# A change to a kernel

A Trainium2 kernel in raw Bass. Each change is traced through the code before it is run; then its result is given, and at the end why.

## The inputs

The reference program's inputs, by name, type and shape:

~~~text
x: float32 [8, 512, 1024]
ctx_2048: float32 [8, 512, 1024]
g_xattn: float32 [1]
g_ffn: float32 [1]
L0_xattn_time_decay: float32 [1024]
L0_xattn_time_first: float32 [1024]
L0_ffn_conv_w: float32 [1024, 2]
L0_ffn_Wq: float32 [1024, 512]
L0_ffn_Wk: float32 [1024, 512]
L0_ffn_Wv: float32 [1024, 1024]
L0_ffn_Wg: float32 [1024, 1024]
L0_ffn_router_w: float32 [16, 64, 2]
L0_ffn_Wout: float32 [1024, 1024]
~~~

## The kernel

This version passes the check below. Parts that the changes do not touch are left out, as marked.

~~~python
from contextlib import ExitStack
import concourse.bass as bass
from concourse import mybir
F32 = mybir.dt.float32
I32 = mybir.dt.int32
F16 = mybir.dt.float16
BF16 = mybir.dt.bfloat16
ALU = mybir.AluOpType
ACT = mybir.ActivationFunctionType
AX_X = mybir.AxisListType.X
P = 128
NB = 8
TT = P // NB
SEG = TT + 1
C = 1024
KC = C // P
SQ = 32
CB = C // SQ
BB = SQ // TT
HALF = C // 2
H = 16
DK = 32
DV = 64
BLK = 32
NBLK = P // BLK
HG = 4
NG = H // HG
EPS = 1e-5
SHIFT = 40.0
U_MAX = 87.0
TINY = 1e-30
LN_BOUND = float(C) ** 0.5
HEAD_BOUND = float(DV) ** 0.5
W_TOP = 2.0 ** 14
H_TOP = 2.0 ** 15
LN2 = 0.6931471805599453
SEED_SLOPE = -LN2 / 2.0 ** 23
SEED_BIAS = 127.0 * LN2 - 0.0298
G_TOP = 2.0 ** 14
UNITS = ("q", "k", "v0", "v1", "g0", "g1", "o0", "o1")
UQ, UK, UV, UG, UO = 0, 1, 2, 4, 6
def flamingo_layer(nc, x, ctxt, g_xattn, g_ffn, decay_cols, first_cols, conv_cols, w_q, w_k, w_v, w_g,
                   router, w_out, identity, causal, cos_rows, sin_rows, count_rows, head_rows, out):
    T = x.shape[1]
    N = T // TT
    LOOPED = (N - 4) // 4 * 4
    w_src = [w_q, w_k, w_v[:, 0:HALF], w_v[:, HALF:C], w_g[:, 0:HALF], w_g[:, HALF:C],
             w_out[:, 0:HALF], w_out[:, HALF:C]]
    with ExitStack() as ctx:
        def sb(name, shape, dt=F32):
            return ctx.enter_context(nc.sbuf_tensor(name, shape, dt))
        def bank(name):
            return ctx.enter_context(nc.psum_tensor(name, [P, HALF], F32))
        def sem(name):
            return ctx.enter_context(nc.semaphore(name))
        NU = len(UNITS)
        UW = KC * HALF
        big = sb("big", [P, 2 * UW * NU + 4 * UW], F16)
        def hi_of(u):
            return big[:, 2 * UW * u:2 * UW * u + UW]
        def lo_of(u):
            return big[:, 2 * UW * u + UW:2 * UW * (u + 1)]
        def stage_of(u):
            return big[:, 2 * UW * u + UW:2 * UW * (u + 1) + UW].bitcast(F32)
        work = big[:, 2 * UW * NU:].bitcast(F32)
        x_ring = sb("x_ring", [P, 4, C])
# ... lines 67 to 70 left out
        fa = sb("fa", [P, C])
        fb = sb("fb", [P, C])
        h_hi = sb("h_hi", [P, C], F16)
        h_lo = sb("h_lo", [P, C], F16)
        sg = work[:, 0:C]
        o_sb = work[:, C:2 * C]
        v = work[:, 2 * C:3 * C]
        route = work[:, 3 * C:3 * C + HALF // 2].bitcast(BF16)
        reach = work[:, 3 * C + HALF // 2:3 * C + HALF // 2 + P // 2].bitcast(BF16)
        fold = work[:, 3 * C + HALF // 2 + P // 2:3 * C + HALF // 2 + P // 2 + BLK]
        turn = work[:, 3 * C + HALF:4 * C]
        to_batch = turn[:, 0:P]
        w_route = turn[:, P:2 * P]
        q_sb = work[:, 4 * C:4 * C + HALF]
        k_sb = work[:, 4 * C + HALF:5 * C]
        rot_q = work[:, 5 * C:5 * C + HALF]
        rot_k = work[:, 5 * C + HALF:6 * C]
        probs, same_m = rot_q, rot_k
        g_split = work[:, 6 * C:7 * C].bitcast(F16)
        gt_hi, gt_lo = g_split[:, 0:C], g_split[:, C:2 * C]
        squares = work[:, 6 * C:7 * C]
        tmp = work[:, 7 * C:8 * C]
        sink = work[:, 4 * C:6 * C].bitcast(BF16)
        ones = work[:, 6 * C:6 * C + P]
        diag = (work[:, 6 * C + P:6 * C + 2 * P], work[:, 6 * C + 2 * P:6 * C + 3 * P])
        w_mean = work[:, 6 * C + 3 * P:6 * C + 3 * P + KC * H // 2]
        routed = (x_ring[:, 3, :], tmp)
        ident = sb("ident", [P, P])
        causal_m = sb("causal_m", [P, P])
        cos2 = sb("cos2", [P, DK])
        sin2 = sb("sin2", [P, DK])
        cnt_c = sb("cnt_c", [P, 1])
        small = sb("small", [P, 373])
        at = [0]
        def col(n):
            at[0] += n
            return small[:, at[0] - n:at[0]]
        dk = col(CB)
        eu = col(CB)
        cw0, cw1 = col(KC), col(KC)
        mx = col(len(UNITS) + 1)
        sw = col(len(UNITS) + 1)
# ... lines 113 to 125 left out
        sgn = col(H)
        pr = col(H)
        coef = col(H)
        ctmp = col(H)
        ossq = col(H)
        ftmp = col(H)
        fac = col(H)
        gmx = col(1)
        grc = col(1)
        gsc = col(1)
        usc = col(2)
        seed_b, minus_one, half_c = col(1), col(1), col(1)
        carry_b = sb("carry_b", [P, CB * BB])
        carry_a = sb("carry_a", [P, CB * BB])
        ps_t = (bank("ps_t0"), bank("ps_t1"))
        ps_g = (bank("ps_g0"), bank("ps_g1"))
        ps_s = (bank("ps_s0"), bank("ps_s1"))
        ps_o = (bank("ps_o0"), bank("ps_o1"))
        ps_sc = ps_t + ps_s
        s_const, s_w = sem("const_loaded"), [sem(f"weight_loaded{n}") for n in range(NU)]
        s_x, s_vl, s_store = sem("x_loaded"), sem("v_loaded"), sem("out_stored")
        s_max, s_wsum, s_diag, s_row, s_wall, s_wsc, s_whi, s_wlo = (sem(n) for n in
            ("max_done", "wsum_done", "bound_diag", "bound_row", "wbound_all", "wscale_done", "whi_done", "wlo_done"))
        s_router, s_base = sem("router_loaded"), sem("base_done")
# ... lines 150 to 161 left out
        s_seed, s_near, s_nr, s_cor, s_poly = (sem(n) for n in
            ("den_seeded", "den_near_one", "num_seeded", "num_corrected", "poly_done"))
        s_bn2, s_ag2, s_rs2, s_nb2, s_xn = (sem(n) for n in
            ("bn2", "aggr2", "rstd2", "nbias2", "xn_done"))
        s_z, s_z2, s_pre, s_h, s_hhi, s_hlo = (sem(n) for n in
            ("conv_now", "conv_past", "conv_done", "h_done", "h_hi_done", "h_lo_done"))
        s_q, s_k, s_vc = sem("q_copied"), sem("k_copied"), sem("v_copied")
        s_r1q, s_r1k, s_rq, s_rk = sem("rot_q_part"), sem("rot_k_part"), sem("rot_q"), sem("rot_k")
        s_qt, s_kt = sem("qt_copied"), sem("kt_copied")
        s_dl = sem("route_logits")
        s_wprod, s_wroute, s_wmean, s_wcentred = (sem(n) for n in
            ("w_times_router", "w_route_done", "w_mean_done", "w_centred"))
        s_sgp, s_sgn, s_th, s_pr, s_cum, s_cf = (sem(n) for n in
            ("sign_part", "sign_done", "tanh_done", "prob_done", "cum_done", "coef_done"))
        s_sm = sem("dve_small")
        s_p, s_route, s_rt, s_same = (sem(n) for n in
            ("probs_done", "route_signs", "route_matmul", "same_route"))
        s_gmt = sem("gate_max_by_batch")
        s_tcc = sem("tables_copied")
# ... lines 181 to 189 left out
        def wait_lo(eng, u):
            eng.wait_ge(s_wlo, 2 * (u + 1))
        seg_rows = seg[:, :].rearrange("p (s t) -> p s t", t=SEG)
        def cbt(ap):
            return ap.rearrange("p (c b t) -> p c b t", c=CB, b=BB)
        def per_chunk(cols, lo, hi, n):
            return cols[:, lo:hi].rearrange("p (c o) -> p c o", o=1).to_broadcast([P, hi - lo, n])
        def per_head(cols, lo, hi, n):
            return cols[:, lo:hi].rearrange("p (h o) -> p h o", o=1).to_broadcast([P, hi - lo, n])
        def by_time(ap):
            return ap.rearrange("p (b t) -> p t b", t=TT)
        def by_batch(ap):
            return ap.rearrange("p (t b) -> p b t", b=NB)
        def as_is(ap):
            return ap
        def by_head(ap, d):
            return ap.rearrange("p (h d) -> p h d", d=d)
        def after(eng, s, value):
            if not isinstance(value, int) or value > 0:
                eng.wait_ge(s, value)
        def opening(i):
            return isinstance(i, int) and i == 0
        def pipeline(eng, step):
            step(0, 0, True, True, True, False, False)
            step(1, 1, True, True, True, True, False)
            with eng.Fori(2, LOOPED - 1, 4) as i:
                for r in range(4):
                    step(i + r, (2 + r) % 4, True, True, True, True, True)
            for i in range(LOOPED + 2, N - 2):
                step(i, i % 4, True, True, True, True, True)
            step(N - 2, (N - 2) % 4, True, True, False, True, True)
            step(N - 1, (N - 1) % 4, True, False, False, True, True)
            step(N, N % 4, False, False, False, True, True)
            step(N + 1, (N + 1) % 4, False, False, False, False, True)
        def rotate(eng, E, i, half_of_tmp, src, dst, parts, done):
            scratch = tmp[:, half_of_tmp * HALF:(half_of_tmp + 1) * HALF]
            s4 = src.rearrange("p (h s d) -> p h s d", h=H, s=2)
            t4 = scratch.rearrange("p (h s d) -> p h s d", h=H, s=2)
            half = DK // 2
            E.tensor_tensor(by_head(dst, DK), by_head(src, DK),
                            cos2[:, :].rearrange("p (o d) -> p o d", o=1).to_broadcast([P, H, DK]), ALU.mult)\
             .then_inc(parts, 1)
            for s in range(2):
                E.tensor_tensor(t4[:, :, s, :], s4[:, :, 1 - s, :],
                                sin2[:, s * half:(s + 1) * half].rearrange("p (o d) -> p o d", o=1)
                                .to_broadcast([P, H, half]), ALU.mult).then_inc(parts, 1)
            eng.wait_ge(parts, 3 * (i + 1))
            E.tensor_tensor(dst, dst, scratch, ALU.add).then_inc(done, 1)
        @block.sync
        def _(sp):
            def load_x(j, slot):
                sp.dma_start(x_ring[:, slot, :], x[:, bass.ds(j * TT, TT), :]).then_inc(s_x, 16)
            def load_v(j):
                sp.dma_start(vx[:, :], ctxt[:, bass.ds(j * TT, TT), :]).then_inc(s_vl, 16)
            def load_unit(u):
                sp.dma_start(stage_of(u).rearrange("p (k n) -> p k n", k=KC),
                             w_src[u].rearrange("(k p) n -> p k n", p=P)).then_inc(s_w[u], 16)
# ... lines 247 to 267 left out
            def step(i, slot, main, nxt, nxt2, prev, prev2):
                if prev2:
                    after(sp, s_fin, 2 * (i - 1))
                    sp.dma_start(out[:, bass.ds((i - 2) * TT, TT), :], x_ring[:, (slot + 2) % 4, :])\
                      .then_inc(s_store, 16)
                if nxt2:
                    after(sp, s_store, 16 * (i - 1))
                    sp.wait_ge(s_x, 16 * (i + 2))
                    load_x(i + 2, (slot + 2) % 4)
                    after(sp, s_xnp, 2 * (i + 2))
                    load_v(i + 2)
# ... lines 279 to 281 left out
        def _(pe):
            def transposes(dst, src, s, order):
                for n in range(4):
                    last = nc.tensor.transpose(order(dst[:, n * P:(n + 1) * P]), src[:, n * P:(n + 1) * P], ident[:, :])
                last.then_inc(s, 1)
            def project(dst, a_hi, a_lo, u, s, part=None, before_last=None):
                chunks = range(KC) if part is None else range(part * KC // 2, (part + 1) * KC // 2)
                for kc in chunks:
                    hi, lo = (a[:, kc * P:(kc + 1) * P] for a in (a_hi, a_lo))
                    nc.tensor.matmul(dst[:, :], hi, hi_of(u)[:, kc * HALF:(kc + 1) * HALF], start=(kc == 0), stop=False)
                    nc.tensor.matmul(dst[:, :], hi, lo_of(u)[:, kc * HALF:(kc + 1) * HALF], start=False, stop=False)
                    if before_last is not None and kc == KC - 1:
                        before_last()
                    last = nc.tensor.matmul(dst[:, :], lo, hi_of(u)[:, kc * HALF:(kc + 1) * HALF], start=False, stop=(kc == KC - 1))
                if part != 0:
                    last.then_inc(s, 1)
            def unit_ready(i, u):
                if opening(i):
                    pe.wait_ge(s_whi, 2 * (u + 1))
                    wait_lo(pe, u)
            def step(i, slot, main, nxt, nxt2, prev, prev2):
                n, p = i + 1, i - 1
                if main:
                    if not opening(i):
                        route_logits(i)
                    unit_ready(i, UQ)
                    bank_free(i, 0, prev2)
                    after(pe, s_hlo, 2 * i + 1)
                    project(ps_g[0], h_hi, h_lo, UQ, s_qp, 0)
                    after(pe, s_hlo, 2 * (i + 1))
                    project(ps_g[0], h_hi, h_lo, UQ, s_qp, 1)
                if prev:
                    gate_max_turn(p)
                if main:
                    unit_ready(i, UK)
                    bank_free(i, 1, prev2)
                    project(ps_g[1], h_hi, h_lo, UK, s_kp)
                    if opening(i):
                        for r in range(5, 9):
                            bound_row(r)
                        pe.wait_ge(s_wroute, 8)
                        route_logits(i)
                    sign_sums(i)
                    unit_ready(i, UV)
                    after(pe, s_q, i + 1)
                    project(ps_g[0], h_hi, h_lo, UV, s_vp)
                    after(pe, s_rq, i + 1)
                    transposes(ps_t[0], rot_q, s_qtp, as_is)
                    unit_ready(i, UV + 1)
                    after(pe, s_k, i + 1)
                    project(ps_g[1], h_hi, h_lo, UV + 1, s_vp)
                    after(pe, s_sgn, i + 1)
                    after(pe, s_th, 2 * i + 1)
                    after(pe, s_rk, i + 1)
                    transposes(ps_t[1], rot_k, s_ktp, as_is)
                    same_route(i)
# ... lines 338 to 366 left out
                        if g == 0 and nxt:
                            xn_transposes(n, main)
                        if main:
                            values(i, g)
            def bank_free(i, g, prev2):
                if prev2:
                    after(pe, s_fin, 2 * (i - 2) + g + 1)
                else:
                    after(pe, s_sg, 2 * (i - 1) + g + 1)
            def route_logits(i):
                after(pe, s_h, i + 1)
                for kc in range(KC):
                    last = nc.tensor.matmul(ps_t[1][:, 0:H], fa[:, kc * P:(kc + 1) * P], w_route[:, kc * H:(kc + 1) * H],
                                            start=(kc == 0), stop=(kc == KC - 1))
                last.then_inc(s_dl, 1)
            def gate_max_turn(p):
                after(pe, s_gm2, p + 1)
                after(pe, s_p, 4 * (p + 1))
                nc.tensor.matmul(ps_s[1][:, H:H + 1], to_batch, gmx, start=True, stop=True).then_inc(s_gmt, 1)
            def sign_sums(i):
                after(pe, s_sgn, i + 1)
                after(pe, s_us, i)
                after(pe, s_p, 4 * i)
                nc.tensor.matmul(ps_s[1][:, 0:H], causal_m[:, :], sgn, start=True, stop=True).then_inc(s_cump, 1)
            def same_route(i):
                after(pe, s_route, i + 1)
                after(pe, s_cum, i + 1)
                nc.tensor.matmul(ps_s[1][:, :], reach, route, start=True, stop=True).then_inc(s_rt, 1)
            def xn_transposes(n, main):
                for g in range(2):
                    after(pe, s_xn, 2 * n + g + 1)
                    if main:
                        after(pe, s_p, 4 * (n - 1) + g + 1)
                    transposes(ps_t[g], vx[:, g * HALF:(g + 1) * HALF], s_xnp, by_batch)
            def scores_ready(i):
                after(pe, s_qt, i + 1)
                after(pe, s_kt, i + 1)
                after(pe, s_p, 4 * i)
                after(pe, s_same, i + 1)
            def scores(i):
                for g in range(NG):
                    for n in range(NBLK):
                        for h in range(HG):
                            dims = slice(h * DK, (h + 1) * DK)
                            tokens = slice(g * P + n * BLK, g * P + (n + 1) * BLK)
                            last = nc.tensor.matmul(ps_sc[h][n * BLK:(n + 1) * BLK, g * BLK:(g + 1) * BLK],
                                                    k_sb[dims, tokens], q_sb[dims, tokens], start=True, stop=True)
                last.then_inc(s_sp, 1)
            def values_ready(i, g):
                after(pe, s_p, 4 * (i + 1))
                after(pe, s_vc, 2 * i + g + 1)
                after(pe, s_gtlo, 2 * (i - 1) + g + 1)
                after(pe, s_gthi, 2 * (i - 1) + g + 1)
            def values(i, g):
                for h in range(8 * g, 8 * g + 8):
                    for n in range(NBLK):
                        rows = slice(n * BLK, (n + 1) * BLK)
                        last = nc.tensor.matmul(ps_o[g][rows, (h - 8 * g) * DV:(h - 8 * g + 1) * DV],
                                                probs[rows, h * BLK:(h + 1) * BLK], v[rows, h * DV:(h + 1) * DV],
                                                start=True, stop=True)
                last.then_inc(s_op, 1)
            def bound_row(n):
                pe.wait_ge(s_diag, n + 1)
                nc.tensor.matmul(ps_s[n % 2][:, 0:P], ones, diag[n % 2], start=True, stop=True).then_inc(s_row, 1)
            def rows_by_time(src, width, count):
                pe.wait_ge(s_tc, count)
                nc.tensor.transpose(ps_t[0][0:width, 0:P], src, ident[:, :]).then_inc(s_tp, 1)
                pe.wait_ge(s_tc, count + 1)
                nc.tensor.transpose(ps_t[1][:, 0:width], turn[0:width, 0:P], ident[0:width, 0:width])\
                  .then_inc(s_tp, 1)
# ... lines 437 to 450 left out
        def _(act):
            A = nc.scalar.activation
# ... lines 453 to 462 left out
            def bound_unit(u):
                act.wait_ge(s_w[u], 16)
                after(act, s_wsum, u)
                A(sink, stage_of(u), ACT.Abs, accum_out=mx[:, u:u + 1]).then_inc(s_wsum, 1)
            def split_unit(u):
                act.wait_ge(s_wsc, u + 1)
                if u > 0:
                    wait_lo(act, u - 1)
                if u in (UV, UV + 1):
                    act.wait_ge(s_wcentred, u - UV + 1)
                for part in (slice(0, UW // 2), slice(UW // 2, UW)):
                    A(hi_of(u)[:, part], stage_of(u)[:, part], ACT.Copy, scale=sw[:, u:u + 1]).then_inc(s_whi, 1)
            def exp_k(j, slot):
                act.wait_ge(s_nb1, j + 1)
                after(act, s_ekt, 2 * j)
                after(act, s_ev, j)
                after(act, s_y, j)
                for g in range(2):
                    part = slice(g * HALF, (g + 1) * HALF)
                    A(ek[:, part], x_ring[:, slot, part], ACT.Exp, scale=rs1, bias=nb1).then_inc(s_e, 1)
            def seed(n):
                act.wait_ge(s_den, n + 1)
                act.wait_ge(s_ekt, 2 * (n + 1))
                act.wait_ge(s_ev, n + 1)
                A(ek[:, :], fa[:, :].bitcast(I32), ACT.Exp, scale=SEED_SLOPE, bias=seed_b).then_inc(s_seed, 1)
            def polynomial(n):
                act.wait_ge(s_near, n + 1)
                act.wait_ge(s_nr, n + 1)
                A(ek[:, :], fa[:, :], ACT.Square, bias=minus_one).then_inc(s_poly, 1)
                act.wait_ge(s_poly, 2 * n + 1)
                A(ek[:, :], ek[:, :], ACT.Square, bias=half_c).then_inc(s_poly, 1)
            def step(i, slot, main, nxt, nxt2, prev, prev2):
                n, p = i + 1, i - 1
                if prev:
                    after(act, s_up, 2 * p)
                    for g in range(2):
                        after(act, s_op, 2 * p + g + 1)
                        A(squares[:, g * HALF:(g + 1) * HALF], ps_o[g][:, :], ACT.Square).then_inc(s_sq, 1)
                if main:
                    act.wait_ge(s_qp, i + 1)
                    after(act, s_sp, i)
                    A(q_sb, ps_g[0][:, :], ACT.Silu, scale=inv[:, UQ:UQ + 1]).then_inc(s_q, 1)
                    if not opening(i):
                        route_prob(i)
                    act.wait_ge(s_kp, i + 1)
                    A(k_sb, ps_g[1][:, :], ACT.Copy, scale=inv[:, UK:UK + 1]).then_inc(s_k, 1)
                    if opening(i):
                        route_prob(i)
                if nxt:
                    seed(n)
                if main:
                    if opening(i):
                        split_unit(4)
                    copy_v(i, 0)
                    if opening(i):
                        split_unit(5)
                    act.wait_ge(s_qtp, i + 1)
                    A(q_sb, ps_t[0][:, :], ACT.Copy).then_inc(s_qt, 1)
                    copy_v(i, 1)
                    if opening(i):
                        split_unit(6)
                    act.wait_ge(s_ktp, i + 1)
                    A(k_sb, ps_t[1][:, :], ACT.Copy).then_inc(s_kt, 1)
                if nxt:
                    polynomial(n)
                if main:
                    if opening(i):
                        split_unit(7)
                        wait_lo(act, UO + 1)
                    silu_gate(i, 0)
                if prev:
                    for g in range(2):
                        act.wait_ge(s_gtp, 2 * p + g + 1)
                        act.wait_ge(s_ss, p + 1)
                        A(gt_hi[:, g * HALF:(g + 1) * HALF], ps_o[g][:, :], ACT.Copy).then_inc(s_gthi, 1)
                if main:
                    silu_gate(i, 1)
                if nxt:
                    normed_x(n, (slot + 1) % 4)
                    silu_h(n)
                    split_h(n, 0)
                    split_h(n, 1)
                if nxt2:
                    exp_k(i + 2, (slot + 2) % 4)
            def route_prob(i):
                act.wait_ge(s_sgp, i + 1)
                after(act, s_cf, i)
                A(pr, ps_t[1][:, 0:H], ACT.Abs).then_inc(s_th, 1)
                act.wait_ge(s_th, 2 * i + 1)
                A(pr, pr, ACT.Tanh, scale=0.5).then_inc(s_th, 1)
            def normed_x(n, slot):
                act.wait_ge(s_nb2, n + 1)
                act.wait_ge(s_evt, 2 * (n + 1))
                for g in range(2):
                    part = slice(g * HALF, (g + 1) * HALF)
                    A(vx[:, part], x_ring[:, slot, part], ACT.Identity, scale=rs2, bias=nb2).then_inc(s_xn, 1)
            def silu_h(n):
                act.wait_ge(s_pre, n + 1)
                A(fa[:, :], fa[:, :], ACT.Silu).then_inc(s_h, 1)
            def split_h(n, g):
                act.wait_ge(s_h, n + 1)
                after(act, s_gp, 2 * n)
                A(h_hi[:, g * HALF:(g + 1) * HALF], fa[:, g * HALF:(g + 1) * HALF], ACT.Copy,
                  scale=sw[:, len(UNITS):len(UNITS) + 1]).then_inc(s_hhi, 1)
            def silu_gate(i, g):
                act.wait_ge(s_gp, 2 * i + g + 1)
                after(act, s_gt, 2 * i)
                after(act, s_gm, i)
                A(sg[:, g * HALF:(g + 1) * HALF], ps_g[g][:, :], ACT.Silu,
                  scale=inv[:, UG + g:UG + g + 1]).then_inc(s_sg, 1)
            def copy_v(i, g):
                act.wait_ge(s_vp, 2 * i + g + 1)
                after(act, s_op, 2 * i)
                A(v[:, g * HALF:(g + 1) * HALF], ps_g[g][:, :], ACT.Copy,
                  scale=inv[:, UV + g:UV + g + 1]).then_inc(s_vc, 1)
# ... lines 578 to 599 left out
        def _(dve):
            V = nc.vector
            U = len(UNITS)
            def spread(n, u):
                if u == U:
                    dve.wait_ge(s_max, 1)
                else:
                    dve.wait_ge(s_wsum, u + 1)
                after(dve, s_row, n - 1)
                V.tensor_scalar(diag[n % 2], ident[:, :], mx[:, u:u + 1], None, ALU.mult).then_inc(s_diag, 1)
            def scale_of(u, top, count):
                dve.wait_ge(s_row, count)
                V.tensor_reduce(mx[:, u:u + 1], ps_s[(count - 1) % 2][:, 0:P], AX_X, ALU.max).then_inc(s_wall, 1)
                dve.wait_ge(s_wall, count)
                V.tensor_scalar(mx[:, u:u + 1], mx[:, u:u + 1], TINY, None, ALU.max).then_inc(s_sm, 1)
                dve.wait_ge(s_sm, 3 * count - 2)
                V.reciprocal(sw[:, u:u + 1], mx[:, u:u + 1]).then_inc(s_sm, 1)
                dve.wait_ge(s_sm, 3 * count - 1)
                V.tensor_scalar(sw[:, u:u + 1], sw[:, u:u + 1], top, None, ALU.mult).then_inc(s_sm, 1)
                dve.wait_ge(s_sm, 3 * count)
            def set_scale(u):
                scale_of(u, W_TOP, u + 2)
                V.tensor_scalar(inv[:, u:u + 1], mx[:, u:u + 1], mx[:, U:U + 1],
                                LN_BOUND / (W_TOP * H_TOP), ALU.mult, ALU.mult).then_inc(s_wsc, 1)
            def lo_unit(u):
                for h, part in enumerate((slice(0, UW // 2), slice(UW // 2, UW))):
                    dve.wait_ge(s_whi, 2 * u + h + 1)
                    after(dve, s_wlo, 2 * u + h)
                    V.scalar_tensor_tensor(lo_of(u)[:, part], stage_of(u)[:, part], sw[:, u:u + 1], hi_of(u)[:, part],
                                           ALU.mult, ALU.subtract).then_inc(s_wlo, 1)
            def route_chunk(m):
                u, c = m // 4, m % 4
                dve.wait_ge(s_wprod, m + 1)
                V.tensor_reduce(w_route.rearrange("p (k h) -> p k h", h=H)[:, 2 * c:2 * c + 2, 8 * u:8 * u + 8],
                                routed[m % 2].rearrange("p (k h d) -> p k h d", k=2, d=DV), AX_X, ALU.add)\
                 .then_inc(s_wroute, 1)
            def centre(u):
                m = u - UV
                rows = stage_of(u).rearrange("p (r d) -> p r d", d=DV)
                dve.wait_ge(s_w[u], 16)
                after(dve, s_wcentred, m)
                V.tensor_reduce(w_mean, rows, AX_X, ALU.add).then_inc(s_wmean, 1)
                dve.wait_ge(s_wmean, 2 * m + 1)
                V.tensor_scalar(w_mean, w_mean, 1.0 / DV, None, ALU.mult).then_inc(s_wmean, 1)
                dve.wait_ge(s_wmean, 2 * m + 2)
                dve.wait_ge(s_wsum, u + 1)
                dve.wait_ge(s_wprod, 4 * (m + 1))
                V.tensor_tensor(rows, rows, w_mean.rearrange("p (r o) -> p r o", o=1).to_broadcast([P, KC * H // 2, DV]),
                                ALU.subtract).then_inc(s_wcentred, 1)
            def norm_stats(j, src, st, mv, s_bn, s_ag):
                after(dve, s_ag, j)
                for g in range(2):
                    last = V.bn_stats(st[:, 6 * g:6 * g + 6], src[:, g * HALF:(g + 1) * HALF])
                last.then_inc(s_bn, 1)
                dve.wait_ge(s_cv, 9)
                dve.wait_ge(s_bn, j + 1)
                V.bn_aggr(mv, st).then_inc(s_ag, 1)
            def recurrence_terms(n, src, carry, saved, turned, dst, first):
                after(dve, saved, n)
                V.tensor_copy(seg_rows[:, :, 0], carry[:, :]).then_inc(turned, 1)
                V.transpose(seg_rows[:, :, 1:SEG], src).then_inc(turned, 1)
                dve.wait_ge(turned, 2 * (n + 1))
                V.tensor_tensor(cbt(dst), seg_rows[:, :, 1:SEG].rearrange("p (c b) t -> p c b t", b=BB),
                                eu.rearrange("p (c o q) -> p c o q", o=1, q=1).to_broadcast([P, CB, BB, TT]),
                                ALU.mult).then_inc(first, 1)
            def scan(n, first, scanned, carry, saved):
                dve.wait_ge(first, n + 1)
                V.tensor_tensor_scan(seg[:, :], decay[:, :], seg[:, :], 0.0, ALU.mult, ALU.add).then_inc(scanned, 1)
                dve.wait_ge(scanned, n + 1)
                V.tensor_copy(carry[:, :], seg_rows[:, :, TT]).then_inc(saved, 1)
                if isinstance(n, int) and n == 0:
                    V.tensor_copy(seg_rows[:, :, 0], seg_rows[:, :, 1]).then_inc(s_y0, 1)
                    dve.wait_ge(s_y0, 1 if carry is carry_b else 2)
            def add_state(dst, done):
                rows = dst.rearrange("p (s t) -> p s t", t=TT)
                V.tensor_tensor(rows, rows, seg_rows[:, :, 0:TT], ALU.add).then_inc(done, 1)
            def step(i, slot, main, nxt, nxt2, prev, prev2):
                n, p = i + 1, i - 1
                if prev2:
                    final(i - 2, 1, (slot + 2) % 4)
                if prev:
                    dve.wait_ge(s_sq, 2 * (p + 1))
                    V.tensor_reduce(ossq, by_head(squares, DV), AX_X, ALU.add).then_inc(s_ss, 1)
                if nxt:
                    denominator_terms(n)
                if main:
                    signs(i)
                if nxt:
                    denominator_scan(n)
                if prev:
                    out_scale(p)
                if main:
                    dve.wait_ge(s_q, i + 1)
                    after(dve, s_op, 2 * i)
                    rotate(dve, V, i, 0, q_sb, rot_q, s_r1q, s_rq)
                    if opening(i):
                        lo_unit(4)
                if nxt:
                    numerator(n)
                if main:
                    if opening(i):
                        lo_unit(5)
                    route_coefficients(i)
                if prev:
                    dve.wait_ge(s_sgf, p + 1)
                    after(dve, s_gtp, 2 * p)
                    for g in range(2):
# ... lines 707 to 736 left out
                    conv_sum(n)
                if prev:
                    final(p, 0, (slot + 3) % 4)
                if nxt:
                    h_low(n)
            def signs(i):
                dve.wait_ge(s_dl, i + 1)
                after(dve, s_route, i)
                after(dve, s_cump, i)
                V.tensor_scalar(sgn, ps_t[1][:, 0:H], 0.0, 2.0, ALU.is_ge, ALU.mult).then_inc(s_sgp, 1)
                dve.wait_ge(s_sgp, i + 1)
                V.tensor_scalar(sgn, sgn, -1.0, None, ALU.add).then_inc(s_sgn, 1)
            def out_scale(p):
                dve.wait_ge(s_gmt, p + 1)
                after(dve, s_fin, 2 * p)
                V.tensor_tensor(usc, base, ps_s[1][:, H:H + 1].to_broadcast([P, 2]), ALU.mult).then_inc(s_us, 1)
            def route_coefficients(i):
                dve.wait_ge(s_cump, i + 1)
                after(dve, s_cf, i)
                V.tensor_tensor(ctmp, ps_s[1][:, 0:H], sgn, ALU.mult).then_inc(s_cum, 1)
                dve.wait_ge(s_cum, i + 1)
                V.tensor_scalar(ctmp, ctmp, cnt_c[:, :], None, ALU.add).then_inc(s_pr, 1)
                dve.wait_ge(s_pr, 3 * i + 1)
                V.reciprocal(ctmp, ctmp).then_inc(s_pr, 1)
                dve.wait_ge(s_th, 2 * (i + 1))
                V.tensor_scalar(pr, pr, DK ** -0.5, DK ** -0.5, ALU.mult, ALU.add).then_inc(s_pr, 1)
                dve.wait_ge(s_pr, 3 * (i + 1))
                after(dve, s_f, i)
                V.tensor_tensor(coef, pr, ctmp, ALU.mult).then_inc(s_cf, 1)
            def final(p, g, slot):
                part = slice(g * HALF, (g + 1) * HALF)
                dve.wait_ge(s_us, p + 1)
                dve.wait_ge(s_up, 2 * p + g + 1)
                V.scalar_tensor_tensor(x_ring[:, slot, part], ps_g[g][:, :], usc[:, g:g + 1], x_ring[:, slot, part],
                                       ALU.mult, ALU.add).then_inc(s_fin, 1)
            def denominator_terms(n):
                dve.wait_ge(s_e, 2 * (n + 1))
                after(dve, s_hlo, 2 * n)
                after(dve, s_pre, n)
                after(dve, s_dl, n)
                recurrence_terms(n, ek[:, :], carry_b, s_sva, s_ekt, fa[:, :], s_fda)
            def denominator_scan(n):
                scan(n, s_fda, s_sca, carry_b, s_sva)
                add_state(fa[:, :], s_den)
            def numerator(n):
                dve.wait_ge(s_ev, n + 1)
                after(dve, s_yt, n)
                dve.wait_ge(s_den, n + 1)
                recurrence_terms(n, vx[:, :], carry_a, s_svb, s_evt, fb[:, :], s_fdb)
                scan(n, s_fdb, s_scb, carry_a, s_svb)
                add_state(fb[:, :], s_num)
            def recurrence_ratio(n):
                dve.wait_ge(s_seed, n + 1)
                dve.wait_ge(s_num, n + 1)
                V.tensor_tensor(fa[:, :], fa[:, :], ek[:, :], ALU.mult).then_inc(s_near, 1)
                V.tensor_tensor(fb[:, :], fb[:, :], ek[:, :], ALU.mult).then_inc(s_nr, 1)
                dve.wait_ge(s_near, n + 1)
                dve.wait_ge(s_nr, n + 1)
                V.scalar_tensor_tensor(fb[:, :], fa[:, :], 2.0, fb[:, :], ALU.subtract, ALU.mult).then_inc(s_cor, 1)
            def recurrence_output(n):
                dve.wait_ge(s_cor, n + 1)
                dve.wait_ge(s_poly, 2 * (n + 1))
                V.scalar_tensor_tensor(fb[:, :], ek[:, :], 0.75, fb[:, :], ALU.add, ALU.mult).then_inc(s_y, 1)
            def output_transpose(n):
                dve.wait_ge(s_y, n + 1)
                V.transpose(fa[:, :], fb[:, :]).then_inc(s_yt, 1)
            def residual(n, slot):
                xs = x_ring[:, slot, :]
                dve.wait_ge(s_yt, n + 1)
                V.scalar_tensor_tensor(xs, fa[:, :], tg[:, 0:1], xs, ALU.mult, ALU.add).then_inc(s_x2, 1)
                dve.wait_ge(s_x2, n + 1)
                norm_stats(n, xs, st2, mv2, s_bn2, s_ag2)
            def conv_sum(n):
                dve.wait_ge(s_z, 2 * (n + 1))
                dve.wait_ge(s_z2, 2 * (n + 1))
                now = fa[:, :].rearrange("p (r b) -> p r b", b=NB)[:, :, 1:NB]
                past = seg[:, 0:C].rearrange("p (r b) -> p r b", b=NB)[:, :, 0:NB - 1]
                V.tensor_tensor(now, now, past, ALU.add).then_inc(s_pre, 1)
            def h_low(n):
                for g in range(2):
                    dve.wait_ge(s_hhi, 2 * n + g + 1)
                    part = slice(g * HALF, (g + 1) * HALF)
                    V.scalar_tensor_tensor(h_lo[:, part], fa[:, part], sw[:, U:U + 1], h_hi[:, part],
                                           ALU.mult, ALU.subtract).then_inc(s_hlo, 1)
            def conv_products(n, g):
                dve.wait_ge(s_x2, n + 1)
                dve.wait_ge(s_num, n + 1)
                dve.wait_ge(s_xnp, 2 * n + g + 1)
                V.tensor_tensor(fa[:, g * HALF:(g + 1) * HALF].rearrange("p (c n) -> p c n", n=P),
                                ps_t[g][:, :].rearrange("p (c n) -> p c n", n=P),
                                per_chunk(cw1, 4 * g, 4 * g + 4, P), ALU.mult).then_inc(s_z, 1)
                V.tensor_tensor(seg[:, g * HALF:(g + 1) * HALF].rearrange("p (c n) -> p c n", n=P),
                                ps_t[g][:, :].rearrange("p (c n) -> p c n", n=P),
                                per_chunk(cw0, 4 * g, 4 * g + 4, P), ALU.mult).then_inc(s_z2, 1)
            def same(i):
                dve.wait_ge(s_rt, i + 1)
                dve.wait_ge(s_ktp, i + 1)
                V.tensor_tensor(by_head(same_m, BLK), by_head(ps_s[1][:, :], BLK), per_head(sgn, 0, H, BLK),
                                ALU.is_equal).then_inc(s_same, 1)
            def mask(i, h):
                dve.wait_ge(s_sp, i + 1)
                dve.wait_ge(s_same, i + 1)
                if h == 0:
                    after(dve, s_op, 2 * i)
                of_tile = lambda m: m.rearrange("p (g h l) -> p g h l", h=HG, l=BLK)[:, :, h, :]
                V.tensor_tensor(of_tile(probs), by_head(ps_sc[h][:, 0:P], BLK), of_tile(same_m), ALU.mult).then_inc(s_p, 1)
# ... lines 843 to 854 left out
            def first_norm(j, slot):
                dve.wait_ge(s_x, 16 * (j + 1))
                norm_stats(j, x_ring[:, slot, :], st1, mv1, s_bn1, s_ag1)
            def tokens_by_time():
                V.tensor_copy(turn[:, P:P + DK], cos2[:, :]).then_inc(s_tcc, 1)
                V.tensor_copy(turn[:, P + DK:P + 2 * DK], sin2[:, :]).then_inc(s_tcc, 1)
                V.tensor_copy(turn[:, P + 2 * DK:P + 2 * DK + 1], cnt_c[:, :]).then_inc(s_tc, 1)
                dve.wait_ge(s_tcc, 2)
                dve.wait_ge(s_tp, 1)
                V.tensor_copy(turn[0:2 * DK + 1, 0:P].rearrange("p (t b) -> p t b", b=NB), by_time(ps_t[0][0:2 * DK + 1, 0:P]))\
                 .then_inc(s_tc, 1)
                dve.wait_ge(s_tp, 2)
                V.tensor_copy(cos2[:, :], ps_t[1][:, 0:DK]).then_inc(s_tcc, 1)
                V.tensor_copy(sin2[:, :], ps_t[1][:, DK:2 * DK]).then_inc(s_tcc, 1)
                V.tensor_copy(cnt_c[:, :], ps_t[1][:, 2 * DK:2 * DK + 1]).then_inc(s_tc, 1)
                dve.wait_ge(s_tp, 3)
                V.tensor_copy(turn[:, 0:P].rearrange("p (t b) -> p t b", b=NB), by_time(ps_t[0][:, 0:P])).then_inc(s_tc, 1)
                dve.wait_ge(s_tp, 4)
                V.tensor_copy(causal_m[:, :].rearrange("p (t b) -> p t b", b=NB), by_time(ps_t[1][:, 0:P]))\
                 .then_inc(s_tc, 1)
                dve.wait_ge(s_tp, 5)
                V.tensor_copy(reach, ps_t[0][:, 0:P]).then_inc(s_tc, 1)
                V.tensor_copy(to_batch.rearrange("p (b t) -> p b t", t=TT), ident[:, :].rearrange("p (t b) -> p b t", b=NB))\
                 .then_inc(s_tc, 1)
                V.tensor_reduce(fold, ident[:, :].rearrange("p (n l) -> p l n", l=BLK), AX_X, ALU.add)\
                 .then_inc(s_tc, 1)
# ... lines 881 to 893 left out
            V.tensor_copy(cbt(decay[:, :])[:, :, :, 1:SEG],
                          dk.rearrange("p (c o q) -> p c o q", o=1, q=1).to_broadcast([P, CB, BB, TT]))\
             .then_inc(s_cv, 1)
            V.tensor_tensor(cw_abs[:, 0:KC], cw_abs[:, 0:KC], sgn[:, 0:KC], ALU.add).then_inc(s_cv, 1)
            dve.wait_ge(s_cv, 12)
            V.tensor_reduce(mx[:, U:U + 1], cw_abs[:, 0:KC], AX_X, ALU.max).then_inc(s_max, 1)
            spread(0, U)
            scale_of(U, H_TOP / LN_BOUND, 1)
# ... lines 902 to 907 left out
            spread(2, 1)
            recurrence_output(0)
            output_transpose(0)
            residual(0, 0)
            first_norm(1, 1)
            set_scale(1)
            dve.wait_ge(s_router, 16 * 6)
            V.tensor_tensor(x_ring[:, 2, :], x_ring[:, 2, :], x_ring[:, 3, :], ALU.subtract).then_inc(s_base, 1)
            tokens_by_time()
            lo_unit(0)
            conv_products(0, 0)
            conv_products(0, 1)
            conv_sum(0)
            spread(3, 2)
            spread(4, 3)
            route_chunk(0)
            route_chunk(1)
            h_low(0)
            lo_unit(1)
            set_scale(2)
            set_scale(3)
            route_chunk(2)
            route_chunk(3)
            centre(UV)
            for m in range(4, 8):
                route_chunk(m)
            centre(UV + 1)
            spread(5, 4)
            spread(6, 5)
            set_scale(4)
            set_scale(5)
            spread(7, 6)
            spread(8, 7)
            lo_unit(2)
            set_scale(6)
            set_scale(7)
            for g in range(2):
                V.tensor_scalar(base[:, g:g + 1], mx[:, UO + g:UO + g + 1], tg[:, 1:2], HEAD_BOUND / (W_TOP * G_TOP),
                                ALU.mult, ALU.mult).then_inc(s_base, 1)
            lo_unit(3)
            dve.wait_ge(s_base, 3)
            pipeline(dve, step)
        @block.gpsimd
        def _(pool):
            G = nc.gpsimd
            def norm_scale(j, mv, ve, rs, nm, nb, shift, s_ag, s_rs, s_nb):
                pool.wait_ge(s_ag, j + 1)
                G.tensor_tensor(ve, mv[:, 1:2], eps_c[:, 0:1], ALU.add).then_inc(s_rs, 1)
                pool.wait_ge(s_rs, 3 * j + 1)
                G.tensor_tensor(rs, ve, nhalf[:, 0:1], ALU.pow).then_inc(s_rs, 1)
                pool.wait_ge(s_rs, 3 * j + 2)
                after(pool, s_nb, j)
                G.tensor_tensor(nm, mv[:, 0:1], rs, ALU.mult).then_inc(s_rs, 1)
                pool.wait_ge(s_rs, 3 * j + 3)
                G.tensor_tensor(nb, shift, nm, ALU.subtract).then_inc(s_nb, 1)
            def first_scale(j):
                norm_scale(j, mv1, ve1, rs1, nm1, nb1, shift1, s_ag1, s_rs1, s_nb1)
            def second_scale(j):
                norm_scale(j, mv2, ve2, rs2, nm2, nb2, shift2, s_ag2, s_rs2, s_nb2)
            def exp_kv(j):
                pool.wait_ge(s_e, 2 * (j + 1))
                pool.wait_ge(s_vl, 16 * (j + 1))
                G.tensor_tensor(vx[:, :], vx[:, :], ek[:, :], ALU.mult).then_inc(s_ev, 1)
            def router_products(u):
                pool.wait_ge(s_w[UV + u], 16)
                for c in range(4):
                    m = 4 * u + c
                    after(pool, s_wroute, m - 1)
                    G.tensor_tensor(routed[m % 2].rearrange("p (k n) -> p k n", k=2),
                                    stage_of(UV + u)[:, c * C:(c + 1) * C].rearrange("p (k n) -> p k n", k=2),
                                    x_ring[:, 2, u * HALF:(u + 1) * HALF].rearrange("p (o n) -> p o n", o=1)
                                    .to_broadcast([P, 2, HALF]), ALU.mult).then_inc(s_wprod, 1)
# ... lines 980 to 996 left out
            def step(i, slot, main, nxt, nxt2, prev, prev2):
                n, p = i + 1, i - 1
                if prev:
                    head_factors(p)
                    pool.wait_ge(s_f, p + 1)
                    pool.wait_ge(s_gm, p + 1)
                    G.tensor_tensor(by_head(sg, DV), by_head(sg, DV), per_head(fac, 0, H, DV), ALU.mult)\
                     .then_inc(s_sgf, 1)
                if main:
                    pool.wait_ge(s_sgn, i + 1)
                    after(pool, s_rt, i)
                    G.tensor_tensor(by_head(route, BLK), per_head(sgn, 0, H, BLK),
                                    fold.rearrange("p (o l) -> p o l", o=1).to_broadcast([P, H, BLK]), ALU.mult)\
                     .then_inc(s_route, 1)
                    pool.wait_ge(s_k, i + 1)
                    after(pool, s_op, 2 * i)
                    rotate(pool, G, i, 1, k_sb, rot_k, s_r1k, s_rk)
                if nxt:
                    second_scale(n)
                if nxt2:
                    first_scale(i + 2)
                    exp_kv(i + 2)
# ... lines 1019 to 1029 left out
_INPUTS = ("x", "ctx_2048", "g_xattn", "g_ffn", "decay", "first", "conv", "wq", "wk", "wv", "wg", "router", "wout",
# ... lines 1031 to 1046 left out
def kernel(**inputs):
# ... lines 1048 to 1051 left out
    layout = {
        "x": a["x"], "ctx_2048": a["ctx_2048"],
        "g_xattn": a["g_xattn"].reshape(1, 1), "g_ffn": a["g_ffn"].reshape(1, 1),
        "decay": np.tile(a["L0_xattn_time_decay"].reshape(CB, SQ).T, (P // SQ, 1)),
        "first": np.tile(a["L0_xattn_time_first"].reshape(CB, SQ).T, (P // SQ, 1)),
# ... lines 1057 to 1063 left out
    for name in _INPUTS:
        arr = np.ascontiguousarray(layout[name])
        arrays[f"in_{name}"] = arr
        args.append(nc.dram_tensor(f"in_{name}", arr.shape, mybir.dt.from_np(arr.dtype), kind="ExternalInput").ap())
    out = nc.dram_tensor("out", a["x"].shape, F32, kind="ExternalOutput").ap()
# ... lines 1069 to 1072 left out
~~~

## The check

Each version is built for the chip and then run in the instruction-level simulator with its race detector on. The run must end, and the outputs must be finite and agree with the reference within bounds. A version can fail by a data race, a semaphore race, a deadlock, NaN or inf, wrong values, a read of memory that it has not written, or a refusal by the build. The simulator fills memory that was never written with NaN and refuses most reads of bytes that still belong to an earlier tile.

## Change 1, to the kernel above

~~~diff
--- before.py
+++ after.py
@@ -81,6 +81,8 @@
         turn = work[:, 3 * C + HALF:4 * C]
         to_batch = turn[:, 0:P]
         w_route = turn[:, P:2 * P]
+        w_route_hl = turn[:, 2 * P:3 * P].bitcast(F16)
+        logits_t = turn[:, 3 * P:4 * P]
         q_sb = work[:, 4 * C:4 * C + HALF]
         k_sb = work[:, 4 * C + HALF:5 * C]
         rot_q = work[:, 5 * C:5 * C + HALF]
@@ -100,7 +102,7 @@
         cos2 = sb("cos2", [P, DK])
         sin2 = sb("sin2", [P, DK])
         cnt_c = sb("cnt_c", [P, 1])
-        small = sb("small", [P, 373])
+        small = sb("small", [P, 378])
         at = [0]
         def col(n):
             at[0] += n
@@ -134,6 +136,8 @@
         grc = col(1)
         gsc = col(1)
         usc = col(2)
+        r_max, r_bound, r_scale, r_inv = col(1), col(1), col(1), col(1)
+        r_sum = col(H)
         seed_b, minus_one, half_c = col(1), col(1), col(1)
         carry_b = sb("carry_b", [P, CB * BB])
         carry_a = sb("carry_a", [P, CB * BB])
@@ -168,7 +172,8 @@
         s_q, s_k, s_vc = sem("q_copied"), sem("k_copied"), sem("v_copied")
         s_r1q, s_r1k, s_rq, s_rk = sem("rot_q_part"), sem("rot_k_part"), sem("rot_q"), sem("rot_k")
         s_qt, s_kt = sem("qt_copied"), sem("kt_copied")
-        s_dl = sem("route_logits")
+        s_dlp, s_dlc, s_dl = sem("logits_matmul"), sem("logits_copied"), sem("route_logits")
+        s_rw, s_rws = sem("route_weights"), sem("route_weights_scaled")
         s_wprod, s_wroute, s_wmean, s_wcentred = (sem(n) for n in
             ("w_times_router", "w_route_done", "w_mean_done", "w_centred"))
         s_sgp, s_sgn, s_th, s_pr, s_cum, s_cf = (sem(n) for n in
@@ -302,8 +307,6 @@
             def step(i, slot, main, nxt, nxt2, prev, prev2):
                 n, p = i + 1, i - 1
                 if main:
-                    if not opening(i):
-                        route_logits(i)
                     unit_ready(i, UQ)
                     bank_free(i, 0, prev2)
                     after(pe, s_hlo, 2 * i + 1)
@@ -313,18 +316,21 @@
                 if prev:
                     gate_max_turn(p)
                 if main:
+                    if not opening(i):
+                        route_products(i)
                     unit_ready(i, UK)
                     bank_free(i, 1, prev2)
                     project(ps_g[1], h_hi, h_lo, UK, s_kp)
                     if opening(i):
                         for r in range(5, 9):
                             bound_row(r)
-                        pe.wait_ge(s_wroute, 8)
-                        route_logits(i)
-                    sign_sums(i)
+                        pe.wait_ge(s_rw, 8)
+                        route_products(i)
+                    route_logits(i)
                     unit_ready(i, UV)
                     after(pe, s_q, i + 1)
                     project(ps_g[0], h_hi, h_lo, UV, s_vp)
+                    sign_sums(i)
                     after(pe, s_rq, i + 1)
                     transposes(ps_t[0], rot_q, s_qtp, as_is)
                     unit_ready(i, UV + 1)
@@ -373,12 +379,18 @@
                     after(pe, s_fin, 2 * (i - 2) + g + 1)
                 else:
                     after(pe, s_sg, 2 * (i - 1) + g + 1)
+            def route_products(i):
+                after(pe, s_hlo, 2 * (i + 1))
+                for a in (h_hi, h_lo):
+                    for kc in range(KC):
+                        rows = slice(kc % 4 * 2 * H, (kc % 4 + 1) * 2 * H)
+                        last = nc.tensor.matmul(ps_t[1][rows, 0:P], w_route_hl[:, kc * 2 * H:(kc + 1) * 2 * H],
+                                                a[:, kc * P:(kc + 1) * P], start=(a is h_hi and kc < 4),
+                                                stop=(a is h_lo and kc >= 4))
+                last.then_inc(s_dlp, 1)
             def route_logits(i):
-                after(pe, s_h, i + 1)
-                for kc in range(KC):
-                    last = nc.tensor.matmul(ps_t[1][:, 0:H], fa[:, kc * P:(kc + 1) * P], w_route[:, kc * H:(kc + 1) * H],
-                                            start=(kc == 0), stop=(kc == KC - 1))
-                last.then_inc(s_dl, 1)
+                after(pe, s_dlc, i + 1)
+                nc.tensor.matmul(ps_t[1][:, P:P + H], logits_t, r_sum, start=True, stop=True).then_inc(s_dl, 1)
             def gate_max_turn(p):
                 after(pe, s_gm2, p + 1)
                 after(pe, s_p, 4 * (p + 1))
@@ -503,11 +515,12 @@
                     after(act, s_sp, i)
                     A(q_sb, ps_g[0][:, :], ACT.Silu, scale=inv[:, UQ:UQ + 1]).then_inc(s_q, 1)
                     if not opening(i):
-                        route_prob(i)
+                        copy_logits(i)
                     act.wait_ge(s_kp, i + 1)
                     A(k_sb, ps_g[1][:, :], ACT.Copy, scale=inv[:, UK:UK + 1]).then_inc(s_k, 1)
                     if opening(i):
-                        route_prob(i)
+                        copy_logits(i)
+                    route_prob(i)
                 if nxt:
                     seed(n)
                 if main:
@@ -544,10 +557,14 @@
                     split_h(n, 1)
                 if nxt2:
                     exp_k(i + 2, (slot + 2) % 4)
+            def copy_logits(i):
+                act.wait_ge(s_dlp, i + 1)
+                after(act, s_dl, i)
+                A(logits_t, ps_t[1][:, 0:P], ACT.Copy).then_inc(s_dlc, 1)
             def route_prob(i):
                 act.wait_ge(s_sgp, i + 1)
                 after(act, s_cf, i)
-                A(pr, ps_t[1][:, 0:H], ACT.Abs).then_inc(s_th, 1)
+                A(pr, ps_t[1][:, P:P + H], ACT.Abs).then_inc(s_th, 1)
                 act.wait_ge(s_th, 2 * i + 1)
                 A(pr, pr, ACT.Tanh, scale=0.5).then_inc(s_th, 1)
             def normed_x(n, slot):
@@ -633,6 +650,28 @@
                 V.tensor_reduce(w_route.rearrange("p (k h) -> p k h", h=H)[:, 2 * c:2 * c + 2, 8 * u:8 * u + 8],
                                 routed[m % 2].rearrange("p (k h d) -> p k h d", k=2, d=DV), AX_X, ALU.add)\
                  .then_inc(s_wroute, 1)
+            def split_route_weights():
+                V.tensor_reduce(r_sum, ident[:, :].rearrange("p (j h) -> p h j", h=H), AX_X, ALU.add).then_inc(s_rw, 1)
+                dve.wait_ge(s_rw, 2)
+                dve.wait_ge(s_wsc, UV + 2)
+                V.tensor_scalar(r_bound, r_max, mx[:, UV:UV + 1], mx[:, UV + 1:UV + 2], ALU.mult, ALU.max).then_inc(s_rw, 1)
+                dve.wait_ge(s_rw, 3)
+                V.tensor_scalar(r_bound, r_bound, TINY, None, ALU.max).then_inc(s_rw, 1)
+                dve.wait_ge(s_rw, 4)
+                V.reciprocal(r_scale, r_bound).then_inc(s_rw, 1)
+                dve.wait_ge(s_rw, 5)
+                V.tensor_scalar(r_scale, r_scale, W_TOP, None, ALU.mult).then_inc(s_rw, 1)
+                V.tensor_scalar(r_inv, r_bound, mx[:, U:U + 1], LN_BOUND / (W_TOP * H_TOP), ALU.mult, ALU.mult)\
+                 .then_inc(s_rw, 1)
+                dve.wait_ge(s_rw, 7)
+                dve.wait_ge(s_wroute, 8)
+                hl = w_route_hl.rearrange("p (k s h) -> p k s h", s=2, h=H)
+                rows = w_route.rearrange("p (k h) -> p k h", h=H)
+                V.tensor_scalar(r_sum, r_sum, r_inv, None, ALU.mult).then_inc(s_rws, 1)
+                V.tensor_scalar(hl[:, :, 0, :], rows, r_scale, None, ALU.mult).then_inc(s_rws, 1)
+                dve.wait_ge(s_rws, 2)
+                V.scalar_tensor_tensor(hl[:, :, 1, :], rows, r_scale, hl[:, :, 0, :], ALU.mult, ALU.subtract)\
+                 .then_inc(s_rw, 1)
             def centre(u):
                 m = u - UV
                 rows = stage_of(u).rearrange("p (r d) -> p r d", d=DV)
@@ -682,9 +721,6 @@
                     V.tensor_reduce(ossq, by_head(squares, DV), AX_X, ALU.add).then_inc(s_ss, 1)
                 if nxt:
                     denominator_terms(n)
-                if main:
-                    signs(i)
-                if nxt:
                     denominator_scan(n)
                 if prev:
                     out_scale(p)
@@ -694,6 +730,7 @@
                     rotate(dve, V, i, 0, q_sb, rot_q, s_r1q, s_rq)
                     if opening(i):
                         lo_unit(4)
+                    signs(i)
                 if nxt:
                     numerator(n)
                 if main:
@@ -743,7 +780,7 @@
                 dve.wait_ge(s_dl, i + 1)
                 after(dve, s_route, i)
                 after(dve, s_cump, i)
-                V.tensor_scalar(sgn, ps_t[1][:, 0:H], 0.0, 2.0, ALU.is_ge, ALU.mult).then_inc(s_sgp, 1)
+                V.tensor_scalar(sgn, ps_t[1][:, P:P + H], 0.0, 2.0, ALU.is_ge, ALU.mult).then_inc(s_sgp, 1)
                 dve.wait_ge(s_sgp, i + 1)
                 V.tensor_scalar(sgn, sgn, -1.0, None, ALU.add).then_inc(s_sgn, 1)
             def out_scale(p):
@@ -773,7 +810,6 @@
                 dve.wait_ge(s_e, 2 * (n + 1))
                 after(dve, s_hlo, 2 * n)
                 after(dve, s_pre, n)
-                after(dve, s_dl, n)
                 recurrence_terms(n, ek[:, :], carry_b, s_sva, s_ekt, fa[:, :], s_fda)
             def denominator_scan(n):
                 scan(n, s_fda, s_sca, carry_b, s_sva)
@@ -914,6 +950,8 @@
             dve.wait_ge(s_router, 16 * 6)
             V.tensor_tensor(x_ring[:, 2, :], x_ring[:, 2, :], x_ring[:, 3, :], ALU.subtract).then_inc(s_base, 1)
             tokens_by_time()
+            dve.wait_ge(s_base, 1)
+            V.tensor_reduce(r_max, x_ring[:, 2, :], AX_X, ALU.max, apply_absolute_value=True).then_inc(s_rw, 1)
             lo_unit(0)
             conv_products(0, 0)
             conv_products(0, 1)
@@ -931,6 +969,7 @@
             centre(UV)
             for m in range(4, 8):
                 route_chunk(m)
+            split_route_weights()
             centre(UV + 1)
             spread(5, 4)
             spread(6, 5)
~~~

### Trace

1. The diff, hunk by hunk:
   - Names `w_route_hl` = `turn[:, 2P:3P]` as F16 (256 columns) and `logits_t` = `turn[:, 3P:4P]`.
   - `small` goes from 373 to 378 columns.
   - Adds four `col(1)` and `r_sum = col(H)`.
   - Adds semaphores s_dlp, s_dlc, s_rw, s_rws.
   - PE: `route_logits(i)` at the top of step is dropped; `route_products(i)` goes after `gate_max_turn`, `route_logits(i)` after the UK projection, `sign_sums(i)` after the first UV projection.
   - PE bodies: products write `ps_t[1][rows, 0:P]`, logits write `ps_t[1][:, P:P+H]`.
   - ACT: `copy_logits`; `route_prob` follows the k copy and reads P:P+H.
   - DVE: `split_route_weights` is new; `signs(i)` moves from before `denominator_scan` to after `rotate` and the opening `lo_unit(4)`, and reads P:P+H.
   - DVE: `after(dve, s_dl, n)` is removed from `denominator_terms`.
   - DVE startup: `r_max` reduction and the `split_route_weights()` call.

2. Do the new views overlap anything? `turn` is 512 columns of F32. `tokens_by_time` uses up to P + 65 = 193, and `w_route` ends at 256. `w_route_hl` occupies 256..383, which is 256 F16 = KC*2H. `logits_t` occupies 384..511. No overlap among printed views.

3. `small` grows by 5 while 4 + 16 = 20 columns are added. The printed allocations in the old kernel are dk 32, eu 32, cw0 and cw1 16, mx and sw 18, seven of H = 112, and 8 singles and pair, giving 218. Lines 113 to 125 hold the rest, up to 155. The old total may have had 15 spare columns (358 used would give exactly 378). The deciding lines are left out, so no fault is established.

4. Is the product arithmetic right? For kc = 5, rows = 32..63, lhsT is [128, 32], rhs is [128, 128], and the output is [32, 128]. `start` is set for h_hi with kc 0..3, once in each 32-partition quadrant. The Trainium skill's PSUM page says the first flag clears the bank's bits only in the quadrants written, so the four groups are independent; kc 4..7 and all of h_lo accumulate. Row 32j + 16s + h holds head h. `r_sum` folds the identity by row mod 16, so `route_logits` sums all eight rows of a head. The arithmetic holds.

5. Scales: the stored weight is w*W_TOP/r_bound, and h is scaled by H_TOP/(LN_BOUND*mx[U]). `r_inv` = r_bound*mx[U]*LN_BOUND/(W_TOP*H_TOP) undoes both. `r_bound` is max(r_max*mx[UV], mx[UV+1]), an odd formula rather than r_max times the larger. Each mx is a sum over 4096 absolute weights, whereas a route weight sums 64 products, so overflow is unlikely, and any positive bound cancels in the scales.

6. s_rw counts: r_max 1, r_sum 2, bound 3, TINY 4, reciprocal 5, scale 6, inv 7, low half 8. The waits at 2, 3, 4, 5, 7 each come after the increments they need, all on DVE. `s_wsc` >= UV + 2 = 4 is reached by `set_scale(3)`, called earlier. `s_rws` >= 2 covers the high half before the low half reads it. PE waits `s_rw` 8. The values are consistent.

7. Is the removed `s_dl` wait in `denominator_terms` still needed? It guarded PE's read of `fa`, and PE no longer reads `fa` for logits. The remaining readers are `split_h` and `h_low`, and `after(dve, s_hlo, 2 * n)` covers both, since `h_low` waits s_hhi. This closes.

8. Can `h_hi` be overwritten while products read it? `split_h(n)` waits `s_gp` >= 2n, whose gate projections go after products on PE, and the tensor engine page states matmuls complete in program order. `h_low` waits s_hhi. Closed.

9. Bank ps_t[1]: products of step i wait `s_hlo` 2(i+1), later than `conv_products(i)`, which reads that bank. `route_logits` waits `s_dlc` i+1, after ACT's copy. `signs` waits s_dl and `route_prob` waits s_sgp. The rot_k transposes wait `s_sgn` i+1 and `s_th` 2i+1, so both reads are finished. `logits_t` is rewritten only after s_dl i. Closed.

10. Do the moved waits form a cycle in a steady step, i = 5? ACT: q copy (s_q 6), copy_logits (s_dlp 6), k copy, route_prob (s_sgp 6). DVE: denominator_scan, out_scale (s_gmt 5), rotate (s_q 6), signs (s_dl 6). PE: UQ, gate_max_turn(4), products, UK, route_logits (s_dlc 6), UV, sign_sums (s_sgn 6). route_prob needs signs, which needs route_logits, which needs copy_logits, issued earlier on ACT. No cycle appears there.

11. The opening step, i = 0, differs. DVE runs:
   `rotate(dve, V, i, 0, q_sb, rot_q, s_r1q, s_rq)`, then `if opening(i): lo_unit(4)`, then `signs(i)`.
   `lo_unit(4)` begins with `dve.wait_ge(s_whi, 2 * u + h + 1)`, that is s_whi >= 9, and then >= 10.

12. Who raises s_whi to 9? The only printed incrementer is `split_unit`, two per unit. Units 0 to 3 give 8. `split_unit(4)` is called in ACT's `step`, under `if main: if opening(i):`, after `seed(n)`. Lines 578 to 599 are left out, but the printed step calls 4, 5, 6 and 7 there, with `unit_ready` counting 2(u+1); the numbering leaves only units 0 to 3 before the pipeline.

13. What stands before `split_unit(4)` on ACT at i = 0? q copy, k copy, `copy_logits(0)`, then the unconditional `route_prob(0)`, which starts `act.wait_ge(s_sgp, 1)`. s_sgp is incremented only by the first instruction of `signs`. On DVE `signs(0)` now stands behind `lo_unit(4)`.

14. So the ring is: ACT waits s_sgp 1 in `route_prob(0)`, before issuing `split_unit(4)`. DVE waits s_whi 9 in `lo_unit(4)`, before issuing `signs(0)`. Neither stream passes its wait. Before the change `signs(i)` preceded `denominator_scan`, hence preceded `lo_unit(4)`, so s_sgp reached 1 first. PE offers no escape: after `route_logits(0)` it goes to `unit_ready(0, UV)` and the UV projection, then stops in `sign_sums(0)` on s_sgn 1.

15. Does something earlier stop the kernel? PE's s_rw 8 wait is met by `split_route_weights`, which needs only s_wsc 4 and s_wroute 8, both independent of step 0. `spread(5, 4)` to `spread(8, 7)` follow and PE serves bound rows 5..8 before products. Startup therefore reaches step 0 as intended.

16. Weighing: the ring of step 14 lies in the first pipeline step, depends on no timing, and is met on every schedule. The column count of step 3 is only an open question about unseen lines, and would be a build refusal if those lines used all 373. The new accesses to ps_t[1], `h_hi` and `w_route_hl` are ordered. The forecast is a deadlock between the Scalar and Vector streams at i = 0.

Verdict before the run: it deadlocks (chance of passing: 4 in 100).

### Result

The version deadlocked.

~~~text
DeadlockException: Deadlock detected!
simulate(): machine quiescent with 26 timeline(s) still parked — deadlock:
  core 0 I-354: parked on SemWait { wait: SyncWait { sync_type: semaphore, id: 191, ant_name: Some("sign_done"), wait_mode: sem_ge_imm, wait_value: Some(1), wait_reg: None }, receive_overhead_ns: 29 }
  core 0 I-3680: parked on SemWait { wait: SyncWait { sync_type: semaphore, id: 190, ant_name: Some("sign_part"), wait_mode: sem_ge_imm, wait_value: Some(1), wait_reg: None }, receive_overhead_ns: 8 }
  core 0 I-4585: parked on SemWait { wait: SyncWait { sync_type: semaphore, id: 118, ant_name: Some("whi_done"), wait_mode: sem_ge_imm, wait_value: Some(9), wait_reg: None }, receive_overhead_ns: 11 }
  core 0 I-5780: parked on SemWait { wait: SyncWait { sync_type: semaphore, id: 191, ant_name: Some("sign_done"), wait_mode: sem_ge_imm, wait_value: Some(1), wait_reg: None }, receive_overhead_ns: 35 }
[cut]
~~~

## Trying a fix

Steps 11 to 14 found this: `I-3680` on `sign_part` 1 is `route_prob(0)`, `I-4585` on `whi_done` 9 is `lo_unit(4)`, and both `sign_done` 1 waits are downstream. The message is cut. `signs` must be issued before `lo_unit(4)`.

~~~diff
--- before.py
+++ after.py
@@ -729,7 +729,7 @@
                     after(dve, s_op, 2 * i)
                     rotate(dve, V, i, 0, q_sb, rot_q, s_r1q, s_rq)
+                    signs(i)
                     if opening(i):
                         lo_unit(4)
-                    signs(i)
                 if nxt:
                     numerator(n)
~~~

`signs(0)` then needs only `s_dl` 1, reached through `copy_logits(0)`, which stands ahead of `route_prob(0)`. Its increment frees `route_prob(0)`, and `split_unit(4)` follows, so `lo_unit(4)` gets its counts. No count or space changes, and later steps keep their order. The remaining risk is a fault past step 0 that the deadlock hid, such as the left-out loads into `x_ring` slot 2 or the accuracy of the split logits; this looks smaller than the chance of a pass. Chance of passing: 85 in 100.

The patched version passed the check.

The run, in the simulator and not on a chip, confirms that the deadlock is gone and that the check meets no further fault. The patch cures the fault: at i = 0 `signs(0)` is issued before `lo_unit(4)`, and each moved call stays in the change. Placing `route_prob(0)` after `split_unit(4)` on ACT would likely also serve, so the try's "must" is stricter than the fault requires.

## Why change 1 failed

The decisive rule comes from the code: each engine issues its stream in order, so a wait must not stand before the instruction that lets the other engine meet it. In the original kernel `signs(i)` stood before `denominator_scan`, and so before `lo_unit(4)`; the opening step needs the second order as long as `route_prob(0)` stands before `split_unit(4)`.

A chip would hang as well: the debugging page of the Trainium skill names an unsatisfiable set of semaphore waits as a cause of hangs. Not run on a chip.

The trace in hindsight. The forecast was right, and by the real cause. Steps 11 to 14 decided it, and they hold; the patched version changes only the order that they name, and it passes.

Step 3 rested on left-out columns; its doubt is settled, since the version was built and ran to the deadlock. Step 12 inferred the earlier split calls from unit numbering, and the stop at 9 agrees. Step 5 guessed at overflow, and its cancelling of the bound also assumes `r_max` equal on all partitions, which the left-out loads would have to show. The patched version keeps that scaling and met the check. Step 15's "needs only" is too narrow: `split_route_weights` also needs the `s_rw` count of the `r_max` reduction, which waits for `s_base` 1. That reduction stands earlier on the same stream, so the step's conclusion is unchanged.

To carry over. When a signalling call such as `signs(i)` is moved later on one engine, list every wait that it now follows, including those of calls made only in the opening iteration, and see whether the increment that meets one of them comes, directly or through other engines, only after a wait for the moved call's semaphore.
